# A change to a kernel

A Trainium2 kernel in raw Bass. Each change is traced through the code before it is run; then its result is given, and at the end why.

## The kernel

This version passes the check below. Parts that the changes do not touch are left out, as marked.

~~~python
from contextlib import ExitStack
import concourse.bass as bass
from concourse import mybir
ALU = mybir.AluOpType
ACT = mybir.ActivationFunctionType
F32 = mybir.dt.float32
F32R = mybir.dt.float32r
BF16 = mybir.dt.bfloat16
I32 = mybir.dt.int32
U32 = mybir.dt.uint32
U16 = mybir.dt.uint16
I16 = mybir.dt.int16
AX_X = mybir.AxisListType.X
P = 128
RSQRT_MAGIC = 1597463007.0
TOPK = 2
EXACT = 4096
GNN_EPS = 1e-5
EXPERT_EPS = 1e-6
def gnn_moe_kernel(nc, x, src, dst, img, wf, bf, wi, bi, wa, ba, wn, bn, wim, bim, wap, bap,
                   router, w1, b1, w2, b2, ffn_gamma, ffn_beta,
                   w_self, w_neigh, l1_bias, l1_gamma, l1_beta, out, xf_dram, y_dram):
    N, D = x.shape
    NB = N // P
    DC = D // P
    NJ = N // 512
    JB = 512 // P
    EC = src.shape[1]
    KI, R = img.shape[1], img.shape[2]
    PJ = wf.shape[1]
    PC = PJ // P
    NE, F = w1.shape[0], w1.shape[2]
    FC = F // P
    NCH = (N * TOPK + NE * (P - 1)) // P
    SW = 32
    CT, CW = 4, 32
    RB = R // 2
    NQ = N // CT
    OWN_BANKS = (4, 5, 6, 7)
    AHEAD = 2
    BETA_BANKS = (5, 6, 1, 2, 7, 3, 6, 7, 6, 7, 6, 7)
    GC = 4
    EG = EC // GC
    WIN = 24
    XS = 4
    XG = NJ
    GB = NB // XG
    GROUPS = ((0, 2), (2, 4), (4, 6), (6, 8), (8, 10), (10, 11), (11, 12))
    ROUTE_BANKS = (4, 4, 4, 4, 4, 2, 3)
    XR, TR = 4, 2
    PAIR = 2
    ALU_GROUPS = ((0, 4), (4, 8), (8, 12))
    HB = 8
    assert 3 * EG == 8 * R and R % 3 == 0 and PC == 2 and NCH <= SW and D == 512 and NJ == 3 and NCH == 31
    with ExitStack() as ctx:
        def sb(name, shape, dt=F32):
            return ctx.enter_context(nc.sbuf_tensor(name, shape, dt))
        def sem(name):
            return ctx.enter_context(nc.semaphore(name))
        ps = ctx.enter_context(nc.psum_tensor("ps", [P, 8, 512], F32))
        AX = 0
        AW = AX + NB * D
        AH = AW + NE * DC * F
        AT = AH + NB * D
        AN = AT + NB * D
        def beneath(name, start, size):
            with ExitStack() as place:
                if start:
                    place.enter_context(nc.sbuf_tensor(name + "_before", [P, start], F32))
                return place.enter_context(nc.sbuf_tensor(name, [P, size], F32R))
# ... lines 71 to 76 left out
        def at(start, size):
            return arena[:, start:start + size]
# ... lines 79 to 107 left out
        work_r = beneath("work_r", 0, 6656)
        work = sb("work", [P, 6656])
# ... lines 110 to 118 left out
        OC = 2 * GC
        WW = NB * WIN
        def pair_rows(start, n, pairs):
            return at(start, n * pairs).bitcast(I16).rearrange("p (a n c) -> p a n c", a=pairs, c=2)
        num_win = pair_rows(AH, WW, 1)
        oh_win = [pair_rows(AH + (k + 1) * WW * OC // 2, WW, GC).bitcast(BF16) for k in range(4)]
        oh_lo = [pair_rows((AW, AH - DC * PJ)[k // 2] + (k % 2) * P * OC // 2, P, GC).bitcast(BF16) for k in range(4)]
        assert P * OC == DC * PJ and 5 * WW * OC // 2 <= NB * D and DC * (2 * PJ + 3 * D) <= NE * DC * F
        RA = R + 1
        att_all = work[:, 0:NB * RA].rearrange("p (b r) -> p b r", b=NB)
        att = att_all[:, :, 0:R]
        wa_col = work[:, 0:4 * CW].rearrange("p (m r) -> p m r", m=PC)
        logits_T = at(AN, 2 * NQ).rearrange("p (h n) -> p h n", h=2)
        att_red = work[:, 448:448 + NB]
        att_inv = work[:, 464:464 + NB]
        attT = work[:, 512:512 + N]
        gate_T = work_r[:, 4096:4096 + N]
        xb = work[:, 1024:2048].rearrange("p (b d) -> p b d", b=2)
        xsT = work[:, 2048:3072].rearrange("p (b c n) -> p b c n", b=2, c=DC)
        hbT = work[:, 3584:3584 + 2 * F].rearrange("p (b c n) -> p b c n", b=2, c=FC)
        yt = work[:, 4096:5120].rearrange("p (b d) -> p b d", b=2)
        yu = work[:, 5120:6144].rearrange("p (b d) -> p b d", b=2)
        l1g_row = work[:, 0:D]
        l1b_row = work[:, D:2 * D]
        cfb = [work_r[:, a:a + NB * P].rearrange("p (b n) -> p b n", b=NB) for a in (3584, 3584 + NB * P)]
        cf = [work_r[:, a:a + NB * P].rearrange("p (b n) -> p b n", b=NB) for a in (5120, 2048)]
        into = at(AN + NB * D - N, N)
        hot = work[:, 1024:1024 + 4 * 48].rearrange("p (b c) -> p b c", b=4)
# ... lines 147 to 150 left out
        is_act = work[:, 1408:1408 + 2 * NB].rearrange("p (b k) -> p b k", b=NB)
        nib_i = work[:, 1440:1440 + NB * 3].bitcast(I32).rearrange("p (b c) -> p b c", b=NB)
        val_i = work[:, 1488:1488 + NB].bitcast(I32)
        shift_i = work[:, 1504:1504 + 2 * NB].bitcast(I32).rearrange("p (b k) -> p b k", b=NB)
        shift_f = work[:, 1536:1536 + 2 * NB].rearrange("p (b k) -> p b k", b=NB)
# ... lines 156 to 186 left out
        img_out = work[:, 4608:4608 + D]
# ... lines 188 to 196 left out
        over_bf = sb("over_bf", [P, 1], BF16)
        over = sb("over", [P, 1], I32)
        deg_inv = base_f[:, 0:NB]
        rw_sb = sb("rw_sb", [P, DC, NE])
        logits = sb("logits", [P, NB, NE])
        top_v = sb("top_v", [P, NB, 8])
        top_i = sb("top_i", [P, NB, 8], U32)
        top_f = sb("top_f", [P, TOPK, NB])
        gate_d = sb("gate_d", [P, NB])
        gate_e = sb("gate_e", [P, NB])
        gates = sb("gates", [P, TOPK, NB])
        sel = sb("sel", [P, TOPK, NB, NE])
        sel_bf = sb("sel_bf", [P, (2 * NB - 1) * NE], BF16)
        gate_w = sb("gate_w", [P, 2, NB, NE])
        gate_r = work_r[:, 4096 + N:4096 + N + NB * 4 * NE].rearrange("p (b k e) -> p b k e", b=NB, k=4)
        b1_col = sb("b1_col", [P, NE * FC])
        beta_sb = sb("beta_sb", [4 * NE, D])
        beta_r = sb("beta_r", [4 * NE, D], F32R)
        odd_part = work[:, 4496:4498]
        odd_i = work[:, 4498:4499].bitcast(I32)
        pos = work[:, 5216:5216 + NB * NE].rearrange("p (b e) -> p b e", b=NB)
        pos_t = work[:, 5120:5120 + NB * NE].rearrange("p (b e) -> p b e", b=NB)
        cnt_i = sb("cnt_i", [P, NE], I32)
        cnt_f = sb("cnt_f", [P, NE])
        end_f = sb("end_f", [P, NE])
        off_f = sb("off_f", [P, NE])
        one_f = sb("one_f", [P, NE])
        slot_f = sb("slot_f", [P, TOPK, NB])
        slot_i = sb("slot_i", [P, TOPK, NB], I32)
        slot_hi = sb("slot_hi", [P, TOPK, NB], I32)
        slot_lo = sb("slot_lo", [P, TOPK, NB], I32)
        lo_oh = work[:, 2560:2560 + NB * P].bitcast(BF16).rearrange("p (k b n) -> p k b n", k=TOPK, b=NB)
        hi_oh = work[:, 4096:4096 + NB * 2 * SW].bitcast(BF16).rearrange("p (k b n) -> p k b n", k=TOPK, b=NB)
# ... lines 230 to 245 left out
        gnnw_in = sem("gnnw_in")
        x_again = [sem(f"x_again{g}") for g in range(XG)]
        w1_in = sem("w1_in")
        w2_in = sem("w2_in")
        b1_in = sem("b1_in")
        b2_in = sem("b2_in")
        gamma_in = sem("gamma_in")
        l1w_in = sem("l1w_in")
        xf_out = [sem(f"xf_out{i}") for i in range(XR)]
        img_out_zero = sem("img_out_zero")
        img_out_ps = sem("img_out_ps")
        img_out_ready = sem("img_out_ready")
        g0_ps = sem("g0_ps")
        logits_read = sem("logits_read")
        consts_ready = sem("consts_ready")
        pool_order = sem("pool_order")
        dve_order = sem("dve_order")
        edge_oh = sem("edge_oh")
        edge_oh_used = sem("edge_oh_used")
        pass_out = sem("pass_out")
        src_k_ready = sem("src_k_ready")
        edges_f = sem("edges_f")
        base_ps = sem("base_ps")
        outside_ready = sem("outside_ready")
        outside_ps = sem("outside_ps")
# ... lines 271 to 275 left out
        counts_zero = sem("counts_zero")
        counts_ready = sem("counts_ready")
        scales_ready = sem("scales_ready")
        var_ready = sem("var_ready")
# ... lines 280 to 282 left out
        tr_sb = sem("tr_sb")
# ... lines 284 to 325 left out
        beta_in = sem("beta_in")
# ... lines 327 to 352 left out
        TR_X, TR_ATT = 0, NB
        TR_XF = TR_ATT + NJ
        TR_GATE = TR_XF + NB
# ... lines 356 to 361 left out
        def _(sp):
# ... lines 363 to 378 left out
            sp.wait_ge(img_out_zero, 1)
            sp.dma_start(img_out[R:RA, :], bap.rearrange("(o d) -> o d", o=1)).then_inc(gnnw_in, 16)
            sp.dma_start(rw_sb[:], router.rearrange("(k p) n -> p k n", p=P)).then_inc(gnnw_in, 16)
            sp.dma_start(b1_col[:], b1).then_inc(b1_in, 16)
# ... lines 383 to 389 left out
            for g in range(XG):
                sp.dma_start(x_sb[:, g * GB:(g + 1) * GB, :], xb_dram[:, g * GB:(g + 1) * GB, :]).then_inc(
                    x_again[g], 16)
            sp.wait_ge(h1_ps, DC * NJ)
            sp.dma_start(w1v[:, NE - 1:NE], w1d[:, NE - 1:NE]).then_inc(w1_in, 16)
            sp.wait_ge(out_ps, NB)
# ... lines 396 to 403 left out
            def store(j, b):
                sp.wait_ge(yg_ready, j + 1)
                sp.dma_start(y_dram[bass.ds(j * P, P), :], yu[:, b, :]).then_inc(y_out[b], 16)
# ... lines 407 to 428 left out
        def _(pool):
            pool.memset(counts[:].rearrange("p b n -> p (b n)").bitcast(F32), 0.0).then_inc(counts_zero, 1)
            pool.memset(img_out[0:RA, :], 0.0).then_inc(img_out_zero, 1)
            pool.memset(ident[:], 0.0).then_inc(pool_order, 1)
            pool.memset(before_bf[:], 0.0).then_inc(pool_order, 1)
            pool.memset(row0, 0.0).then_inc(pool_order, 1)
            pool.wait_ge(pool_order, 3)
            pool.memset(row0[0:1, :], 1.0).then_inc(consts_ready, 1)
            pool.affine_select(out=ident[:], in_=ident[:], compare_op=ALU.not_equal, fill=1.0, base=0,
                               pattern=[[-1, P]], channel_multiplier=1).then_inc(consts_ready, 1)
            pool.affine_select(out=before_bf[:], in_=before_bf[:], compare_op=ALU.is_ge, fill=1.0, base=0,
                               pattern=[[-1, P]], channel_multiplier=1).then_inc(consts_ready, 1)
            pool.memset(ones_bf[:], 1.0).then_inc(consts_ready, 1)
            pool.memset(count_max[:], 0.0).then_inc(consts_ready, 1)
            pool.iota(iota_n, pattern=[[1, N]], base=0, channel_multiplier=0).then_inc(consts_ready, 1)
            pool.iota(iota_i[:], pattern=[[1, P]], base=0, channel_multiplier=0).then_inc(consts_ready, 1)
            pool.iota(key_i, pattern=[[0, 3], [1, 16]], base=-32, channel_multiplier=0).then_inc(consts_ready, 1)
            pool.iota(iota_pi[:], pattern=[[1, 1]], base=0, channel_multiplier=1).then_inc(consts_ready, 1)
            def gather(j):
                if j == 0:
                    pool.wait_ge(tok_ready, 2)
                    for i in range(XR):
                        pool.wait_ge(xf_out[i], 16 * NB // XR)
                if j >= XS:
                    pool.wait_ge(xs_ps, j - XS + 1)
                    pool.wait_ge(xb_ready, j - XS + 1)
                pool.indirect_dma_start(out=xs[j % XS], out_offset=None, in_=xf_dram,
                                        in_offset=bass.IndirectOffsetOnAxis(tok[:, j:j + 1], 0)
                                        ).then_inc(xs_in[j % XS], 16)
            def scale(j):
                e = pool.value_load(chunk_e[0:1, j:j + 1], min_val=0, max_val=NE - 1)
                if j == 0:
                    pool.wait_ge(gamma_in, 16)
                pool.wait_ge(yu_ready, j + 1)
                pool.tensor_tensor(yu[:, j % 2, :], yu[:, j % 2, :], gamma_row[:, bass.ds(e * D, D)],
                                   ALU.mult).then_inc(yg_ready, 1)
# ... lines 465 to 490 left out
        def _(pe):
            mm = nc.tensor.matmul
            def turn(t, pieces):
                if t >= 2:
                    pe.wait_ge(tr_sb, t - 1)
                for to, fr in pieces:
                    last = nc.tensor.transpose(to, fr, ident[0:fr.shape[0], 0:fr.shape[0]])
                last.then_inc(tr_ps, 1)
            def turn_rows(t0, rows, n0, b0, b1):
                for b in range(b0, b1):
                    pe.wait_ge(xn_ready, n0 + b + 1)
                    bank = ps[:, 6 + (t0 + b) % 2, :]
                    turn(t0 + b, [(bank[:, c * P:(c + 1) * P], rows[:, b, c * P:(c + 1) * P]) for c in range(DC)])
            pe.wait_ge(consts_ready, 9)
            for j in range(NJ):
                turn_rows(TR_X, xn, 0, j * JB, (j + 1) * JB)
                if j == NJ - 1:
                    pe.wait_ge(edges_f, 1)
                    pe.wait_ge(tr_sb, TR_X + NB)
                    mm(ps[:, 7, 0:EG], row0, dst_f[:, 0:EC:GC], start=True, stop=True).then_inc(base_ps, 1)
                    pe.wait_ge(img_in, 64)
                    for m in range(PC):
# ... lines 513 to 516 left out
                pe.wait_ge(attw_in, 48)
                pe.wait_ge(tr_sb, TR_X + (j + 1) * JB)
                for m in range(PC):
                    t = j * PC + m
# ... lines 521 to 532 left out
            pe.wait_ge(outside_ready, 1)
            mm(ps[:, 7, EG:EG + 1], ones_bf[:], outside_bf[:], start=True, stop=True).then_inc(outside_ps, 1)
            pe.wait_ge(loose_ready, 1)
            pe.wait_ge(proj_sb, PC * NJ)
            pe.wait_ge(wa_spread, 1)
            def logits_part(r, m):
                pe.wait_ge(tanh_sb, PC * r + m + 1)
                h, k = r // RB, r % RB
                for t in range(CT):
                    last = mm(ps[t * CW:(t + 1) * CW, h, 0:NQ], wa_col[:, m, CW - 1 - k:2 * CW - 1 - k],
                              tanh_t[r % 3][:, m, t * NQ:(t + 1) * NQ], start=(k == 0 and m == 0),
                              stop=(k == RB - 1 and m == PC - 1))
                last.then_inc(att_ps, 1)
            def window_chunk(g, pair, q):
                if q % OC == 0:
                    pe.wait_ge(win_oh, pair + 1)
                if q % GC == 0:
                    pe.wait_ge(win_bank_free, g + 1)
                a, c = q % OC // 2, q % 2
                last = mm(ps[:, 2 + (q // GC) % 4, 0:WW], oh_lo[pair % 4][:, a, :, c],
                          oh_win[pair % 4][:, a, :, c], start=(q % GC == 0), stop=(q % GC == GC - 1))
                if q % GC == GC - 1:
                    last.then_inc(win_ps, 1)
# ... lines 556 to 561 left out
            def count_chunk(k, c, b, start, stop):
                pe.wait_ge(edge_oh, k * EC + c + 1)
                for s in range(2):
                    for j in range(NJ):
                        last = mm(ps[:, 2 + s * NJ + j, :], oh_src[:, b, s * P:(s + 1) * P],
                                  oh_dst[:, b, j * 512:(j + 1) * 512], start=start, stop=stop)
                last.then_inc(edge_oh_used, 1)
# ... lines 569 to 589 left out
            for k in range(DC):
                last = mm(ps[0:RA, 6, :], ctx_T[:, k, :], wap_sb[:, k, :], start=(k == 0), stop=(k == DC - 1))
            last.then_inc(img_out_ps, 1)
            pe.wait_ge(win_bank_free, EG + 4)
            for t in range(DC * NJ):
                j, m = t // DC, t % DC
                if t >= 4:
                    pe.wait_ge(h1_sb, t - 3)
                for k in range(DC):
                    last = mm(ps[:, 2 + t % 4, :], wn_sb[:, k, m * P:(m + 1) * P], xT[:, k, j * 512:(j + 1) * 512],
                              start=(k == 0), stop=(k == DC - 1))
                last.then_inc(h1_ps, 1)
            pe.wait_ge(over_flag, 1)
            mm(ps[:, 1, 0:1], ones_bf[:], over_bf[:], start=True, stop=True)
            for d in range(NB):
                last = mm(ps[:, 1, 16 + d:17 + d], into[:, d * P:(d + 1) * P], one_f[:, 0:1], start=True, stop=True)
            last.then_inc(over_ps, 1)
            pe.wait_ge(att_ready, 1)
            pe.wait_ge(img_out_ready, 1)
            for j in range(NJ):
                bank = ps[0:RA, 6 + (TR_ATT + j) % 2, :]
                turn(TR_ATT + j, [(bank[:, i * P:(i + 1) * P], att_all[:, j * JB + i, :]) for i in range(JB)])
            for b in range(NB):
                pe.wait_ge(h1_sb, DC * (b // JB + 1))
                if b < 4:
                    pe.wait_ge(h1_sb, DC * (NJ - 1) + b + 1)
                else:
                    pe.wait_ge(lo_ready, b - 3)
                for k in range(DC):
                    last = mm(ps[:, 2 + b % 4, :], hT[:, k, b * P:(b + 1) * P], wap_sb[:, k, :], start=(k == 0),
                              stop=(k == DC - 1))
                last.then_inc(g0_ps, 1)
            pe.wait_ge(over_ready, 1)
            n_over = pe.value_load(over[0:1, 0:1], min_val=0, max_val=P)
            def message(d):
                bank = ps[:, d % 4, :]
                if d >= 4:
                    pe.wait_ge(out_read, d - 3)
                mm(bank, attT[0:RA, d * P:(d + 1) * P], img_out[0:RA, :], start=True, stop=False)
                for k in range(DC):
                    mm(bank, hT[:, k, d * P:(d + 1) * P], wap_sb[:, DC + k, :], start=False, stop=False)
                pe.wait_ge(cf_ready, d + 1)
                for b in range(NB):
                    if b == NB - 1:
                        with pe.If(n_over > 0):
                            pe.wait_ge(lo_ready, NB)
                            pe.wait_ge(rest_ready, d + 1)
                            for r in range(NB):
                                for rows in (rows_hi, rows_lo[0]):
                                    last = mm(bank, cf_rest0[:, r, :], rows[:, r, :], start=False, stop=False)
                            last.then_inc(rest_used, 1)
                    if d == 0:
                        pe.wait_ge(lo_ready, b + 1)
                    mm(bank, cf[d % 2][:, b, :], rows_hi[:, b, :], start=False, stop=False)
                    last = mm(bank, cf[d % 2][:, b, :], rows_lo[0][:, b, :], start=False, stop=(b == NB - 1))
                last.then_inc(out_ps, 1)
            def turn_group(g0, g1):
                for b in range(g0, g1):
                    pe.wait_ge(xn_ready, NB + b + 1)
                    bank = ps[:, 6 + (TR_XF + b) % 2, :]
                    turn(TR_XF + b, [(bank[:, c * P:(c + 1) * P], xn2[:, b % XR, c * P:(c + 1) * P]) for c in range(DC)])
            def route_group(g0, g1):
                g = [a for a, _ in GROUPS].index(g0)
                if ROUTE_BANKS[g] < 4:
                    pe.wait_ge(out_read, g1)
                elif g > 0:
                    pe.wait_ge(logits_read, g)
                for b in range(g0, g1):
                    pe.wait_ge(tr_sb, TR_XF + b + 1)
                    for k in range(DC):
                        last = mm(ps[:, ROUTE_BANKS[g], b * NE:(b + 1) * NE], xT2[:, b % TR, k, :], rw_sb[:, k, :],
                                  start=(k == 0), stop=(k == DC - 1))
                last.then_inc(router_ps, 1)
            pe.wait_ge(tr_sb, TR_ATT + NJ)
            for d in range(NB):
                message(d)
                if d >= 2 and d % 2 == 0:
                    turn_group(d - 2, d)
                if d >= 3 and d % 2 == 1:
                    route_group(d - 3, d - 1)
            for b in (NB - 2, NB - 1):
                turn_group(b, b + 1)
                route_group(b, b + 1)
            pe.wait_ge(sel_ready, 1)
            for s in range(NB):
                mm(ps[:, 1, 0:NB * NE], before_bf[:] if s == 0 else ones_bf[:],
                   sel_bf[:, (NB - 1 - s) * NE:(2 * NB - 1 - s) * NE], start=(s == 0), stop=(s == NB - 1))
# ... lines 677 to 688 left out
            for j in range(NJ):
                bank = ps[0:4 * NE, 6 + (TR_GATE + j) % 2, :]
                turn(TR_GATE + j, [(bank[:, i * P:(i + 1) * P], gate_r[:, j * JB + i].rearrange(
                    "p k e -> p (k e)").bitcast(F32)) for i in range(JB)])
            pe.wait_ge(tr_sb, TR_GATE + NJ)
            def gate_beta(b0, b1):
                for b in range(b0, b1):
                    if BETA_BANKS[b] in BETA_BANKS[:b]:
                        pe.wait_ge(beta_read, b - BETA_BANKS[:b][::-1].index(BETA_BANKS[b]))
                    mm(ps[:, BETA_BANKS[b], :], gate_T[0:4 * NE, b * P:(b + 1) * P], beta_r[:],
                       start=True, stop=True).then_inc(beta_ps, 1)
            pe.wait_ge(tok_ready, 2)
            gate_beta(0, 6)
            pe.wait_ge(w2_in, 16)
            def turn_tokens(j, u, turns, free):
                b = u % 2
                pe.wait_ge(xs_in[u % XS], 16 * (turns + 1))
                if free is not None:
                    pe.wait_ge(xs_T, free)
                for c in range(DC):
                    last = nc.tensor.transpose(ps[:, 4 + b, c * P:(c + 1) * P], xs[u % XS][:, c * P:(c + 1) * P], ident[:])
                last.then_inc(xs_ps, 1)
            def expert_of(j):
                return pe.value_load(chunk_e[0:1, bass.ds(j, 1)], min_val=0, max_val=NE - 1)
            def hidden(j, b, free):
                pe.wait_ge(w1_taken, j + 1)
                pe.wait_ge(xs_T, j + 1)
                if free is not None:
                    pe.wait_ge(hidT_sb, free)
                for c in range(FC):
                    for k in range(DC):
                        last = mm(ps[:, b, c * P:(c + 1) * P], w1_now[b][:, k * F + c * P:k * F + (c + 1) * P],
                                  xsT[:, b, k, :], start=(k == 0), stop=(k == DC - 1))
                last.then_inc(hid_ps, 1)
            def expert_out(j, b, free):
                e = expert_of(j)
                pe.wait_ge(hidT_sb, j + 1)
                if free is not None:
                    pe.wait_ge(yt_ready, free)
                for k in range(FC):
                    last = mm(ps[:, 2 + b, :], hbT[:, b, k, :], w2_sb[:, bass.ds(e * (FC * D) + k * D, D)],
                              start=(k == 0), stop=(k == FC - 1))
                last.then_inc(y_ps, 1)
            def expert_step(n, u, turns, more=True):
                hidden(n + u, u % 2, n + (u - 1))
                if more:
                    turn_tokens(n + (u + 1), u + 1, turns, n + u)
                expert_out(n + (u - 1), 1 - u % 2, n + (u - 2) if u > 1 else None)
# ... lines 737 to 754 left out
            def neigh(b):
                pe.wait_ge(tr_sb, TR_X3 + b + 1)
                if b >= 4:
                    pe.wait_ge(lo_ready, NB + b - 3)
                for k in range(DC):
                    last = mm(ps[:, b % 4, :], xT[:, k, b * P:(b + 1) * P], wg_sb[:, k, :], start=(k == 0),
                              stop=(k == DC - 1))
                last.then_inc(g_ps, 1)
            def turn_block(b):
                pe.wait_ge(xn_ready, 2 * NB + b + 1)
                bank = ps[:, 6 + (TR_X3 + b) % 2, :]
                turn(TR_X3 + b, [(bank[:, c * P:(c + 1) * P], xn3[:, b % 4, c * P:(c + 1) * P]) for c in range(DC)])
            def own(b):
                if b >= 4:
                    pe.wait_ge(l1_read, b - 3)
                for k in range(DC):
                    last = mm(ps[:, OWN_BANKS[b % 4], :], xT[:, k, b * P:(b + 1) * P], ws_sb[:, k, :], start=(k == 0),
                              stop=(k == DC - 1))
                last.then_inc(own_ps, 1)
# ... lines 774 to 795 left out
            pe.wait_ge(l1w_in, 64)
            pe.wait_ge(tr_sb, TR_X3 + NB)
            for b in range(AHEAD):
                own(b)
# ... lines 800 to 805 left out
        def _(act):
            def evac(to, fr):
                return nc.scalar.activation(to, fr, ACT.Copy)
            def apply_norm(to, fr, b):
                return nc.scalar.activation(to[:, b, :], fr[:, b, :], ACT.Identity, bias=shift[:, b:b + 1],
                                            scale=rstd[:, b:b + 1])
            def turned_out(t0, b, to):
                act.wait_ge(tr_ps, t0 + b + 1)
                evac(to, ps[:, 6 + (t0 + b) % 2, :].rearrange("p (c n) -> p c n", c=DC)).then_inc(tr_sb, 1)
            def roots(n, g0, g1):
                act.wait_ge(var_ready, n + 1)
                nc.scalar.activation(nt_a[:, g0:g1], var_e[:, g0:g1], ACT.Sqrt).then_inc(root_ready, 1)
            def norm_span(j):
                roots(j, j * JB, (j + 1) * JB)
                act.wait_ge(scales_ready, j + 1)
                for b in range(j * JB, (j + 1) * JB):
                    apply_norm(xn, x_sb, b).then_inc(xn_ready, 1)
# ... lines 823 to 832 left out
            act.wait_ge(img_bias_ready, 1)
            act.wait_ge(proj_sb, PC * NJ)
            def tanh_region(r, u, before):
                for m in range(PC):
                    if before is not None:
                        act.wait_ge(att_ps, PC * 3 * before + (PC * u + m + 1))
                    nc.scalar.activation(tanh_t[u][:, m, :], node_proj[:, m, :], ACT.Tanh,
                                         bias=img_bias[:, m, bass.ds(r, 1)]).then_inc(tanh_sb, 1)
# ... lines 841 to 851 left out
            def h1_tile(t):
                j, m = t // DC, t % DC
                act.wait_ge(h1_ps, t + 1)
                nc.scalar.activation(hT[:, m, j * 512:(j + 1) * 512], ps[:, 2 + t % 4, :], ACT.Identity,
                                     bias=bn_sb[:, m:m + 1]).then_inc(h1_sb, 1)
# ... lines 857 to 860 left out
            nc.scalar.activation(att, att, ACT.Exp).then_inc(att_exp, 1)
            for t in range(DC, DC * NJ):
                h1_tile(t)
            def count_tile(d):
                if d >= 2:
                    act.wait_ge(out_ps, d - 1)
                evac(cf[d % 2], counts[:, :, d * P:(d + 1) * P]).then_inc(cf_ready, 1)
            act.wait_ge(counts_ready, 1)
            act.wait_ge(img_out_ps, 1)
            count_tile(0)
            count_tile(1)
            for j in range(NJ):
                t = TR_ATT + j
                act.wait_ge(tr_ps, t + 1)
                evac(attT[0:RA, j * 512:(j + 1) * 512], ps[0:RA, 6 + t % 2, :]).then_inc(tr_sb, 1)
            for b in range(NB):
                act.wait_ge(g0_ps, b + 1)
                evac(rows_hi[:, b, :], ps[:, 2 + b % 4, :]).then_inc(hi_ready, 1)
            def norm_group(g0, g1):
                act.wait_ge(scales_ready, XG + [a for a, _ in GROUPS].index(g0) + 1)
                for b in range(g0, g1):
                    if b >= XR:
                        act.wait_ge(tr_ps, TR_XF + b - XR + 1)
                        act.wait_ge(xf_out[b % XR], 16 * (b // XR))
                    nc.scalar.activation(xn2[:, b % XR, :], x_sb[:, b, :], ACT.Identity, bias=shift[:, b:b + 1],
                                         scale=rstd[:, b:b + 1]).then_inc(xn_ready, 1)
                for b in range(g0, g1):
                    act.wait_ge(xn_ready, NB + b + 1)
                    act.dma_start(xf_blocks[:, b, :], xn2[:, b % XR, :]).then_inc(xf_out[b % XR], 16)
            def turned_group(g0, g1):
                for b in range(g0, g1):
                    if b >= TR:
                        g = [a for a, _ in GROUPS].index((b - TR) // 2 * 2 if b - TR < NB - 2 else b - TR)
                        act.wait_ge(router_ps, g + 1)
                    turned_out(TR_XF, b, xT2[:, b % TR])
# ... lines 896 to 907 left out
            def tokens_out(j, b, free):
                act.wait_ge(xs_ps, j + 1)
                if free is not None:
                    act.wait_ge(hid_ps, free)
                evac(xsT[:, b], ps[:, 4 + b, :].rearrange("p (c n) -> p c n", c=DC)).then_inc(xs_T, 1)
            def hidden_out(j, b, free):
                e = act.value_load(chunk_e[0:1, bass.ds(j, 1)], min_val=0, max_val=NE - 1)
                act.wait_ge(hid_ps, j + 1)
                if free is not None:
                    act.wait_ge(y_ps, free)
                for c in range(FC):
                    last = nc.scalar.activation(hbT[:, b, c, :], ps[:, b, c * P:(c + 1) * P], ACT.Relu,
                                                bias=b1_col[:, bass.ds(e * FC + c, 1)])
                last.then_inc(hidT_sb, 1)
            def root(j, b):
                act.wait_ge(yv_ready, j + 1)
                nc.scalar.activation(e_mv[:, b, 3:4], e_mv[:, b, 2:3], ACT.Sqrt).then_inc(sd_ready, 1)
            def take_w1(j, b, free):
                e = act.value_load(chunk_e[0:1, bass.ds(j, 1)], min_val=0, max_val=NE - 1)
                if free is not None:
                    act.wait_ge(hid_ps, free)
                evac(w1_now[b], w1_sb[:, bass.ds(e * (DC * F), DC * F)]).then_inc(w1_taken, 1)
            def step(n, u, more=2):
                hidden_out(n + u, u % 2, n + (u - 1))
                if more > 0:
                    tokens_out(n + (u + 1), 1 - u % 2, n + u)
                if more > 1:
                    take_w1(n + (u + 2), u % 2, n + (u + 1))
                root(n + (u - 1), 1 - u % 2)
# ... lines 937 to 941 left out
            for j in range(NJ):
                t = TR_GATE + j
                act.wait_ge(tr_ps, t + 1)
                evac(gate_T[0:4 * NE, j * 512:(j + 1) * 512], ps[0:4 * NE, 6 + t % 2, :]).then_inc(tr_sb, 1)
            tokens_out(0, 0, None)
            act.wait_ge(b1_in, 16)
# ... lines 948 to 962 left out
            def norm_pair(g):
                roots(XG + g, PAIR * g, PAIR * (g + 1))
                act.wait_ge(scales_ready, n0 + g + 1)
                for b in range(PAIR * g, PAIR * (g + 1)):
                    if b >= 4:
                        act.wait_ge(tr_ps, TR_X3 + b - 3)
                    nc.scalar.activation(xn3[:, b % 4, :], x_sb[:, b, :], ACT.Identity, bias=shift[:, b:b + 1],
                                         scale=rstd[:, b:b + 1]).then_inc(xn_ready, 1)
            def high_part(b):
                act.wait_ge(g_ps, b + 1)
                evac(rows_hi[:, b, :], ps[:, b % 4, :]).then_inc(hi_ready, 1)
            def count_block(d):
                if d >= 2:
                    act.wait_ge(l1_ps, d - 1)
                evac(cfb[d % 2], counts[:, :, d * P:(d + 1) * P]).then_inc(cfb_ready, 1)
# ... lines 978 to 1003 left out
        def _(dve):
            order = [0]
            v = nc.vector
            def link(ins):
                order[0] += 1
                ins.then_inc(dve_order, 1)
                dve.wait_ge(dve_order, order[0])
            def newton(to, var, tmp):
                link(v.tensor_tensor(tmp, to, to, ALU.mult))
                link(v.scalar_tensor_tensor(out=tmp, in0=tmp, scalar=-0.5, in1=var, op0=ALU.mult, op1=ALU.mult))
                link(v.scalar_tensor_tensor(out=to, in0=tmp, scalar=1.5, in1=to, op0=ALU.add, op1=ALU.mult))
            def rsqrt(to, var, tmp):
                link(v.tensor_scalar(tmp.bitcast(I32), var.bitcast(I32), 1, None, ALU.logical_shift_right))
                link(v.tensor_scalar(to.bitcast(I32), tmp.bitcast(I32), -1.0, RSQRT_MAGIC, ALU.mult, ALU.add))
                for _ in range(3):
                    newton(to, var, tmp)
            roots = [0]
            def row_scales(g0, g1, act_root=False):
                for b in range(g0, g1):
                    last = v.bn_aggr(mv[:, b, :], stats[:, b, :])
# ... lines 1024 to 1034 left out
                v.scalar_tensor_tensor(out=shift[:, g0:g1], in0=mv[:, g0:g1, 0], scalar=-1.0, in1=rstd[:, g0:g1],
                                       op0=ALU.mult, op1=ALU.mult).then_inc(scales_ready, 1)
            def row_norms(g0, g1, act_root=False):
                for b in range(g0, g1):
                    last = v.bn_stats(stats[:, b, :], x_sb[:, b, :])
                link(last)
                row_scales(g0, g1, act_root)
# ... lines 1042 to 1070 left out
            def window_rows(pair, k):
                for to, n, of in ((oh_lo[k], P, lo_16), (oh_win[k], WW, win_16)):
                    pairs = of[:, bass.ds(OC * pair, OC)].rearrange("p (a c) -> p a c", c=2)
                    last = v.tensor_tensor(to, num_win[:, :, 0:n, :].to_broadcast([P, GC, n, 2]),
                                           pairs.unsqueeze(2).to_broadcast([P, GC, n, 2]), ALU.is_equal)
                last.then_inc(win_oh, 1)
            def window_add(g, u):
                base = dve.value_load(base_i[0:1, bass.ds(g, 1)], min_val=0, max_val=N - WIN)
                dve.wait_ge(win_ps, g + 1)
                dve.wait_ge(win_bank_free, g + 4)
                at_base = counts[:, :, bass.ds(base, WIN)]
                v.tensor_tensor(at_base, at_base, ps[:, 2 + u % 4, 0:WW].rearrange("p (b w) -> p b w", w=WIN),
                                ALU.add).then_inc(win_bank_free, 1)
# ... lines 1084 to 1096 left out
            dve.wait_ge(counts_zero, 1)
            dve.wait_ge(proj_sb, PC * NJ)
            v.memset(nt_b[:, 0:1], 0.0).then_inc(win_bank_free, 4)
            dve.wait_ge(num_ready, 1)
            window_rows(0, 0)
            window_rows(1, 1)
            def window_turn(i, more=True):
                for u in range(8):
                    if u % 2 == 0 and (more or u < 4):
                        window_rows(4 * i + (u // 2 + 2), (u // 2 + 2) % 4)
                    window_add(8 * i + u, u)
# ... lines 1108 to 1111 left out
            def edge_rows(k, c, b):
                v.tensor_scalar(oh_src[:, b, :], iota_n[:, 0:2 * P], src_k[:, bass.ds(c, 1)], None, ALU.is_equal)
                v.tensor_scalar(oh_dst[:, b, :], iota_n, dst_f[:, bass.ds(c, 1)], None,
                                ALU.is_equal).then_inc(edge_oh, 1)
            n_loose = dve.value_load(loose[0:1, 0:1], min_val=0, max_val=P)
            with dve.If(n_loose > 0):
# ... lines 1118 to 1133 left out
                dve.wait_ge(pass_out, NB // 2)
            v.memset(nt_b[:, 0:1], 0.0).then_inc(counts_ready, 1)
            dve.wait_ge(gnnw_in, 96)
            v.tensor_copy(ctx_T[:, :, R], bim_sb[:]).then_inc(img_ctx_ready, 1)
            dve.wait_ge(attw_in, 48)
            dve.wait_ge(logits_turned, 1)
            v.memset(att_all[:, :, R:RA], 1.0)
            att_of = att.rearrange("p (t c) r -> p t c r", t=CT)
            for h in range(2):
                rows = ps[:, h, 0:NQ].rearrange("p (c t r) -> p t c r", c=NQ // P, t=CT)
                last = v.tensor_scalar(att_of[:, :, :, h * RB:(h + 1) * RB], rows[:, :, :, 0:RB], ba_sb[:, 0:1], None,
                                       ALU.add)
            link(last)
            link(v.tensor_reduce(att_red, att, AX_X, ALU.max))
            v.tensor_tensor(att, att, att_red.unsqueeze(2).to_broadcast([P, NB, R]),
                            ALU.subtract).then_inc(att_shift, 1)
            dve.wait_ge(img_out_ps, 1)
            v.tensor_tensor(img_out[0:RA, :], img_out[0:RA, :], ps[0:RA, 6, :], ALU.add).then_inc(img_out_ready, 1)
            dve.wait_ge(counts_ready, 1)
            link(v.tensor_reduce(into, counts[:].rearrange("p b n -> p n b"), AX_X, ALU.add))
            link(v.tensor_reduce(count_max[:], into, AX_X, ALU.max))
            v.tensor_scalar(over_bf[:], count_max[:], float(EXACT), None, ALU.is_gt).then_inc(over_flag, 1)
            dve.wait_ge(att_exp, 1)
            link(v.tensor_reduce(att_red, att, AX_X, ALU.add))
            link(v.reciprocal(att_inv, att_red))
            v.tensor_tensor(att, att, att_inv.unsqueeze(2).to_broadcast([P, NB, R]),
                            ALU.mult).then_inc(att_ready, 1)
            dve.wait_ge(over_ps, 1)
            v.tensor_copy(over[:], ps[:, 1, 0:1]).then_inc(over_ready, 1)
            link(v.tensor_scalar(deg_inv, ps[:, 1, 16:16 + NB], 1.0, None, ALU.max))
            v.reciprocal(deg_inv, deg_inv)
            def rest_tile(d):
                with dve.If(n_over > 0):
                    dve.wait_ge(cf_ready, d + 1)
                    if d >= 1:
                        dve.wait_ge(rest_used, d)
                    v.tensor_tensor(cf_rest0, counts[:, :, d * P:(d + 1) * P], cf[d % 2].bitcast(F32),
                                    ALU.subtract).then_inc(rest_ready, 1)
            for b in range(NB):
                dve.wait_ge(hi_ready, b + 1)
                v.tensor_tensor(rows_lo[0][:, b, :], ps[:, 2 + b % 4, :], rows_hi[:, b, :].bitcast(F32),
                                ALU.subtract).then_inc(lo_ready, 1)
            dve.wait_ge(over_ready, 1)
            n_over = dve.value_load(over[0:1, 0:1], min_val=0, max_val=P)
            rest_tile(0)
            dve.wait_ge(beta_in, 64)
            v.tensor_scalar(odd_i, iota_pi[:], NE.bit_length() - 1, 1, ALU.logical_shift_right, ALU.bitwise_and)
            link(v.tensor_copy(beta_r[:], beta_sb[:]))
            v.tensor_copy(odd_part[:, 0:1], odd_i)
            link(v.tensor_tensor(beta_sb[:], beta_sb[:], beta_r[:].bitcast(F32), ALU.subtract))
            v.tensor_scalar(odd_part[:, 1:2], odd_part[:, 0:1], -1.0, 1.0, ALU.mult, ALU.add)
            link(v.tensor_scalar(beta_sb[:], beta_sb[:], odd_part[0:4 * NE, 0:1], None, ALU.mult))
            v.scalar_tensor_tensor(out=beta_r[:], in0=beta_r[:].bitcast(F32), scalar=odd_part[0:4 * NE, 1:2],
                                   in1=beta_sb[:], op0=ALU.mult, op1=ALU.add).then_inc(beta_ready, 1)
            v.tensor_copy(iota_b, iota_f[:])
# ... lines 1189 to 1280 left out
            def shifted(b0, b1):
                for b in range(b0, b1):
                    dve.wait_ge(beta_ps, b + 1)
                    v.tensor_tensor(x_sb[:, b, :], x_sb[:, b, :], ps[:, BETA_BANKS[b], :],
                                    ALU.add).then_inc(beta_read, 1)
            shifted(0, 6)
            def residual(j, b):
                dve.wait_ge(y_ps, j + 1)
                dve.wait_ge(xb_ready, j + 1)
                v.tensor_tensor(yt[:, b, :], ps[:, 2 + b, :], xb[:, b, :], ALU.add).then_inc(yt_ready, 1)
                dve.wait_ge(yt_ready, j + 1)
                v.bn_stats(e_stats[:, b, :], yt[:, b, :]).then_inc(es_ready, 1)
                dve.wait_ge(es_ready, j + 1)
                v.memset(nt_b[:, 0:1], 0.0)
                v.bn_aggr(e_mv[:, b, 0:2], e_stats[:, b, :]).then_inc(em_ready, 1)
                dve.wait_ge(em_ready, j + 1)
                v.tensor_scalar(e_mv[:, b, 2:3], e_mv[:, b, 1:2], EXPERT_EPS, None, ALU.add).then_inc(yv_ready, 1)
            def scaled(j, b, half):
# ... lines 1299 to 1310 left out
                v.tensor_scalar(yu[:, b, :], yt[:, b, :], e_mv[:, b, 0:1], e_mv[:, b, 7:8],
                                ALU.subtract, ALU.mult).then_inc(yu_ready, 1)
            shifted(6, NB)
            residual(0, 0)
# ... lines 1315 to 1328 left out
            def low_part(b):
                dve.wait_ge(hi_ready, NB + b + 1)
                v.tensor_tensor(rows_lo[1][:, b, :], ps[:, b % 4, :], rows_hi[:, b, :].bitcast(F32),
                                ALU.subtract).then_inc(lo_ready, 1)
            for g in range(NB // PAIR):
                g0, g1 = PAIR * g, PAIR * (g + 1)
# ... lines 1335 to 1380 left out
            def rest_block(d):
                with dve.If(n_over > 0):
                    dve.wait_ge(cfb_ready, d + 1)
                    if d >= 1:
                        dve.wait_ge(rest1_used, d)
                    v.tensor_tensor(cf_rest1, counts[:, :, d * P:(d + 1) * P], cfb[d % 2].bitcast(F32),
                                    ALU.subtract).then_inc(rest1_ready, 1)
            def sum_block(b):
                h = hn[:, b % HB, :]
                dve.wait_ge(own_ps, b + 1)
                link(v.tensor_tensor(h, ps[:, OWN_BANKS[b % 4], :], row_bias[:], ALU.add))
                dve.wait_ge(l1_ps, b + 1)
                v.scalar_tensor_tensor(out=h, in0=ps[:, b % 4, :], scalar=deg_inv[:, b:b + 1], in1=h,
                                       op0=ALU.mult, op1=ALU.add).then_inc(l1_read, 1)
                dve.wait_ge(l1_read, b + 1)
                if b + 1 < NB:
                    rest_block(b + 1)
                return v.bn_stats(stats[:, b, :], h)
            def mark(ins):
                order[0] += 1
                ins.then_inc(dve_order, 1)
                return order[0]
# ... lines 1403 to 1442 left out
_OUTS = [((1536, 512), 'float32')]
def kernel(**inputs):
# ... lines 1445 to 1448 left out
    def cols(a):
        return np.asarray(a).reshape(-1, 128).T
# ... lines 1451 to 1469 left out
    for name, a in laid.items():
        a = np.ascontiguousarray(a)
        arrays[f"in_{name}_dram"] = a
        args.append(nc.dram_tensor(f"in_{name}_dram", a.shape, mb.dt.from_np(a.dtype), kind="ExternalInput").ap())
    for i, (shape, dtype) in enumerate(_OUTS):
        dt = mb.dt.from_np(np.dtype(dtype))
        args.append(nc.dram_tensor(f"out_{i}_dram", shape, dt, kind="ExternalOutput").ap())
    args.append(nc.dram_tensor("tokens_dram", (1536, 512), mb.dt.float32, kind="Internal").ap())
    args.append(nc.dram_tensor("expert_rows_dram", (31 * 128, 512), mb.dt.float32, kind="Internal").ap())
# ... lines 1479 to 1482 left out
~~~

## The check

Each version is built for the chip and then run in the instruction-level simulator with its race detector on. The run must end, and the outputs must be finite and agree with the reference within bounds. A version can fail by a data race, a semaphore race, a deadlock, NaN or inf, wrong values, a read of memory that it has not written, or a refusal by the build. The simulator fills memory that was never written with NaN and refuses most reads of bytes that still belong to an earlier tile.

## Change 1, to the kernel above

~~~diff
--- before.py
+++ after.py
@@ -131,7 +131,9 @@
         logits_T = at(AN, 2 * NQ).rearrange("p (h n) -> p h n", h=2)
         att_red = work[:, 448:448 + NB]
         att_inv = work[:, 464:464 + NB]
-        attT = work[:, 512:512 + N]
+        RU = 64
+        attT = work_r[:, 512:512 + N]
+        img_r = work_r[:, 3584:3584 + 2 * D].rearrange("p (k d) -> p k d", k=2)
         gate_T = work_r[:, 4096:4096 + N]
         xb = work[:, 1024:2048].rearrange("p (b d) -> p b d", b=2)
         xsT = work[:, 2048:3072].rearrange("p (b c n) -> p b c n", b=2, c=DC)
@@ -212,8 +214,8 @@
         b1_col = sb("b1_col", [P, NE * FC])
         beta_sb = sb("beta_sb", [4 * NE, D])
         beta_r = sb("beta_r", [4 * NE, D], F32R)
-        odd_part = work[:, 4496:4498]
-        odd_i = work[:, 4498:4499].bitcast(I32)
+        odd_part = work[:, 480:482]
+        odd_i = work[:, 482:483].bitcast(I32)
         pos = work[:, 5216:5216 + NB * NE].rearrange("p (b e) -> p b e", b=NB)
         pos_t = work[:, 5120:5120 + NB * NE].rearrange("p (b e) -> p b e", b=NB)
         cnt_i = sb("cnt_i", [P, NE], I32)
@@ -255,6 +257,8 @@
         img_out_zero = sem("img_out_zero")
         img_out_ps = sem("img_out_ps")
         img_out_ready = sem("img_out_ready")
+        pads_zero = sem("pads_zero")
+        att_lo = sem("att_lo")
         g0_ps = sem("g0_ps")
         logits_read = sem("logits_read")
         consts_ready = sem("consts_ready")
@@ -444,6 +448,9 @@
             pool.iota(iota_i[:], pattern=[[1, P]], base=0, channel_multiplier=0).then_inc(consts_ready, 1)
             pool.iota(key_i, pattern=[[0, 3], [1, 16]], base=-32, channel_multiplier=0).then_inc(consts_ready, 1)
             pool.iota(iota_pi[:], pattern=[[1, 1]], base=0, channel_multiplier=1).then_inc(consts_ready, 1)
+            pool.wait_ge(counts_ready, 1)
+            pool.memset(work_r[32:RU, 512:512 + N].bitcast(F32), 0.0).then_inc(pads_zero, 1)
+            pool.memset(work_r[32:RU, 3584:3584 + 2 * D].bitcast(F32), 0.0).then_inc(pads_zero, 1)
             def gather(j):
                 if j == 0:
                     pool.wait_ge(tok_ready, 2)
@@ -607,6 +614,8 @@
             pe.wait_ge(att_ready, 1)
             pe.wait_ge(img_out_ready, 1)
             for j in range(NJ):
+                if j >= 2:
+                    pe.wait_ge(att_lo, j - 1)
                 bank = ps[0:RA, 6 + (TR_ATT + j) % 2, :]
                 turn(TR_ATT + j, [(bank[:, i * P:(i + 1) * P], att_all[:, j * JB + i, :]) for i in range(JB)])
             for b in range(NB):
@@ -625,7 +634,8 @@
                 bank = ps[:, d % 4, :]
                 if d >= 4:
                     pe.wait_ge(out_read, d - 3)
-                mm(bank, attT[0:RA, d * P:(d + 1) * P], img_out[0:RA, :], start=True, stop=False)
+                for k in range(2):
+                    mm(bank, attT[0:RU + RA, d * P:(d + 1) * P], img_r[0:RU + RA, k, :], start=(k == 0), stop=False)
                 for k in range(DC):
                     mm(bank, hT[:, k, d * P:(d + 1) * P], wap_sb[:, DC + k, :], start=False, stop=False)
                 pe.wait_ge(cf_ready, d + 1)
@@ -661,6 +671,7 @@
                                   start=(k == 0), stop=(k == DC - 1))
                 last.then_inc(router_ps, 1)
             pe.wait_ge(tr_sb, TR_ATT + NJ)
+            pe.wait_ge(att_lo, NJ)
             for d in range(NB):
                 message(d)
                 if d >= 2 and d % 2 == 0:
@@ -872,6 +883,7 @@
             for j in range(NJ):
                 t = TR_ATT + j
                 act.wait_ge(tr_ps, t + 1)
+                act.wait_ge(pads_zero, 2)
                 evac(attT[0:RA, j * 512:(j + 1) * 512], ps[0:RA, 6 + t % 2, :]).then_inc(tr_sb, 1)
             for b in range(NB):
                 act.wait_ge(g0_ps, b + 1)
@@ -1148,7 +1160,15 @@
             v.tensor_tensor(att, att, att_red.unsqueeze(2).to_broadcast([P, NB, R]),
                             ALU.subtract).then_inc(att_shift, 1)
             dve.wait_ge(img_out_ps, 1)
-            v.tensor_tensor(img_out[0:RA, :], img_out[0:RA, :], ps[0:RA, 6, :], ALU.add).then_inc(img_out_ready, 1)
+            link(v.tensor_tensor(img_out[0:RA, :], img_out[0:RA, :], ps[0:RA, 6, :], ALU.add))
+            dve.wait_ge(pads_zero, 2)
+            for to in (0, RU):
+                last = v.tensor_copy(img_r[to:to + RA, 0, :], img_out[0:RA, :])
+            link(last)
+            for to in (0, RU):
+                last = v.tensor_tensor(img_r[to:to + RA, 1, :], img_out[0:RA, :], img_r[0:RA, 0, :].bitcast(F32),
+                                       ALU.subtract)
+            last.then_inc(img_out_ready, 1)
             dve.wait_ge(counts_ready, 1)
             link(v.tensor_reduce(into, counts[:].rearrange("p b n -> p n b"), AX_X, ALU.add))
             link(v.tensor_reduce(count_max[:], into, AX_X, ALU.max))
@@ -1169,6 +1189,11 @@
                         dve.wait_ge(rest_used, d)
                     v.tensor_tensor(cf_rest0, counts[:, :, d * P:(d + 1) * P], cf[d % 2].bitcast(F32),
                                     ALU.subtract).then_inc(rest_ready, 1)
+            for j in range(NJ):
+                t = TR_ATT + j
+                dve.wait_ge(tr_sb, t + 1)
+                v.tensor_tensor(attT[RU:RU + RA, j * 512:(j + 1) * 512], ps[0:RA, 6 + t % 2, :],
+                                attT[0:RA, j * 512:(j + 1) * 512].bitcast(F32), ALU.subtract).then_inc(att_lo, 1)
             for b in range(NB):
                 dve.wait_ge(hi_ready, b + 1)
                 v.tensor_tensor(rows_lo[0][:, b, :], ps[:, 2 + b % 4, :], rows_hi[:, b, :].bitcast(F32),
~~~

### Trace

1. Hunks in order.
 - Views: `attT` moves from `work` to `work_r` at 512:512+N. `img_r` is new at `work_r` 3584:4608. `RU = 64`.
 - `odd_part`/`odd_i` move from 4496:4499 to 480:483.
 - Semaphores `pads_zero` and `att_lo` are added.
 - Pool: a wait on `counts_ready`, then two memsets of rows 32:64.
 - PE: a wait on `att_lo` for turn j=2, two matmuls over K = RU+RA in `message`, and a wait on `att_lo` NJ.
 - ACT: a wait on `pads_zero` 2 before each attT evacuation.
 - DVE: `img_out` sum linked, two copies and two subtracts into `img_r`, `img_out_ready` moved to the last one, and a three-trip `attT` low-part loop reading banks 6/7.

2. Sizes. NB=12 and N=1536. `att_all` takes NB*RA columns below `att_red` at 448, so RA is at most 37. NCH=31 gives (3072 + 127*NE)//128 = 31, which fits NE=8. R is not printed, but it is divisible by 3 and even for `RB = R // 2`; R=36 gives RA=37, att 0:444 and EG=96. With RA=37, `RU + RA` = 101, within 128 partitions. A smaller RA above 31 also joins the pads without a hole at row 32. Could RA be under 32? Then rows RA:32 would be unwritten. The old map places `att_red` at 448, just above 12*37=444, and `3 * EG == 8 * R` with R=36 gives EG=96; R=30 would give EG=80, RA=31 and one hole at row 31. The printed lines do not settle R exactly, but 448 points to 36.

3. Columns. attT 512:2048, cf[1] 2048:3584, img_r 3584:4608, img_out 4608:5120, cf[0] 5120:6656. They abut without overlap. `work_r` is placed beneath `work` at start 0 with the same size, so both names address the same bytes. `odd_part` at 480:483 lies after att_inv 464:476 and before 512. `l1g_row` covers 480, but its neighbour `l1b_row` overlaps attT, so its load belongs after the last message; its exact issue line is left out. Message 4 needs `out_read` 1, which DVE gives after the beta block in its program, so `out_ps` 12 implies that the odd values are finished with.

4. Who writes every byte the new matmul reads? attT rows 0:37 come from ACT evacuation, rows 32:64 from Pool zeros, rows 64:101 from the DVE subtract. Rows 32:36 are written by both Pool and ACT: `act.wait_ge(pads_zero, 2)` puts ACT second. img_r rows 32:64, both k, come from Pool (2*D columns), rows 0:37 and 64:101 from DVE after `dve.wait_ge(pads_zero, 2)`. Rows 37:63 remain zero. No NaN enters the contraction.

5. Arithmetic. k=0: (hi+lo of att)*hi of img. k=1: (hi+lo)*lo of img. The sum is the full product. `start=(k == 0)` opens the group once; k=1 and all later matmuls accumulate. The low part for both row copies subtracts `img_r[0:RA, 0]`, which holds the rounded value. Each operand is 512 columns or fewer, one bank. Values hold.

6. Operand legality. Memset at start partition 32 spans 32 rows. DVE writes at start 64 span 37 rows. The `img_r` subtract has both SBUF inputs starting at partition 0, so the Trainium skill's hang for two SBUF inputs in different quadrants (VectorE: DVE Perf Modes) does not arise. The attT subtract has one PSUM and one SBUF input; only one is from PSUM, as required. Pool touches SBUF only. Matmul operands both start at partition 0 and are both F32R. The memsets write through `.bitcast(F32)`, the form `counts` already uses; zero has no rounding to lose. Whether the builder objects to an F32 producer is not stated, though exact zeros give it little cause.

7. DVE ordering. The img_out sum is linked before the copies read it. Copies: two instructions, the second linked. Is the first, rows 0:37, complete then? VectorE's queue is strict FIFO, and the link's wait follows an increment on the later instruction, which completes after the earlier one. The subtracts then read rows 0:37. `img_out_ready` sits on the last subtract, so it covers both subtracts and both copies; PE waits for it before any message.

8. PSUM banks 6 and 7. TR_ATT=12: j=0 bank 6, j=1 bank 7, j=2 bank 6. ACT evacuates j=0 and raises `tr_sb` to 13; DVE waits 13, reads bank 6, `att_lo`=1. Meanwhile ACT may read bank 7 for j=1, another bank. PE j=2 waits `att_lo` 1 and `tr_sb` 13 before writing bank 6. DVE j=1 waits `tr_sb` 14, j=2 waits 15. Next bank 6/7 writers are TR_XF turns at d=2, after `pe.wait_ge(att_lo, NJ)`. The image sum's read of bank 6 ends before `img_out_ready`, which precedes turn j=0. No collision.

9. Could the new waits close a cycle? DVE reaches the low loop after `over_ps`, and PE issues over_ps before the attention turns. PE j=2 needs att_lo 1; DVE needs tr_sb 13, from ACT, which needs tr_ps 13 and pads_zero 2. ACT has already passed counts_ready, img_out_ps and count_tile 0 and 1. PE's g0 for b=4 needs `lo_ready` 1; DVE gives that after low trip 2, which needs turn j=2, issued before g0. The chain runs forward. Pool needs `counts_ready`, raised by DVE before it waits for pads_zero. Pool's constants (nine increments) precede the new wait; `gather(0)` follows and needs `tok_ready`, much later. Pool's body at 465 to 490 is left out; the printed gathers and scales do not feed counts.

10. Is the early Pool write safe against old tenants? Formerly ACT wrote attT only at transposition, rows 0:37. Now Pool writes rows 32:64 after `counts_ready`, and img_r sits in 3584:4608 while messages run. DVE's own reads for windows and edge rows precede counts_ready. PE window reads precede via `win_ps`, and the loose path waits on `pass_out`. A buffer read by ACT, such as `node_proj`, would need its last tanh ordered before counts_ready; its placement and the PE interleaving are left out. `wa_col` is 0:128, `logits_T` is in the arena. Printed occupants of 3584:4608 (`hbT`, `yt`, `gate_T`, `hi_oh`, `lo_oh`, `cfb`) belong to routing or later, after the messages; the route output gates them, and the last message precedes the last route group on PE. `odd_part`, the one printed tenant in the beta block, was moved.

11. Weighing. No printed line yields a fault. The riskiest new access is Pool's early memset over 512:2048 and 3584:4608; `pool.wait_ge(counts_ready, 1)` closes it against the printed tenants, while left-out tenants keep some doubt. The second is the shared read of banks 6/7, closed by `tr_sb` and `att_lo`. The forecast is that the version passes.

Verdict before the run: it passes the check (chance of passing: 72 in 100).

### Result

The version passed the check.

## Why change 1 passed

A near version failed with a data race:

~~~text
RaceCondition: Single-core race (core 0)
WRITE(work) without proper synchronization with prior op READ(work_r) which is PE instruction #927, but this WRITE is only synchronized with PE instructions through #925.
Prior Instruction I-3111 :  PE Matmult out=[dt.float32@ps_set:[[4096, 128], [1, 512]]] in=[dt.float32r@work_r_set+4096:[[6656, 101], [1, 512]], dt.float32r@work_r_set+512:[[6656, 101], [1, 128]]] start_tensor_calc=False stop_tensor_calc=False tile_size=(128, 128) tile_position=(0, 0) 
[cut]
~~~

From that version to this one:

~~~diff
--- before.py
+++ after.py
@@ -215,6 +215,6 @@
         beta_sb = sb("beta_sb", [4 * NE, D])
         beta_r = sb("beta_r", [4 * NE, D], F32R)
-        odd_part = work[:, 4496:4498]
-        odd_i = work[:, 4498:4499].bitcast(I32)
+        odd_part = work[:, 480:482]
+        odd_i = work[:, 482:483].bitcast(I32)
         pos = work[:, 5216:5216 + NB * NE].rearrange("p (b e) -> p b e", b=NB)
         pos_t = work[:, 5120:5120 + NB * NE].rearrange("p (b e) -> p b e", b=NB)
~~~

`message` now reads both halves of `img_r`, columns 3584:4608, on `RU + RA` partitions. DVE's beta block runs in the same period: it passes `over_ready` and `beta_in`, and neither orders it after a message. Any scratch it writes must therefore lie outside the message operands. `odd_part = work[:, 480:482]` and `odd_i = work[:, 482:483]` do: they sit past `att_inv` (464:476) and before `attT` (512).

The near version kept them at 4496:4499, inside the k=1 half (4096:4608), as its columns 400 to 402. The message's operands, `work_r_set+4096` with 101 partitions and `work_r_set+512`, are message 0, k=1, PE #927. The unnamed write is likely `v.tensor_scalar(odd_i, ...)`, first of the three. "Only synchronized ... through #925" fits the wait on `hi_ready` 12: #925 is likely the last g0 matmul, before the two message matmuls.

In the kernel before change 1 the address was safe from the messages: their image operand was `img_out` at 4608:5120 and `attT` ended at 2048.

The rule is from the message and the code: a write needs an order after an earlier read of the same bytes, under either name, `work` or `work_r`. On a chip the engines are equally unordered, so stray values could enter the low image rows (not run).

The trace in hindsight. The forecast was right. Steps 3 and 10 touch the deciding place: the map puts 480:483 clear of `img_r`, and step 10 notes that `odd_part` "was moved". Neither says that the beta block runs unordered beside the messages, and step 11 names Pool's memset as the riskiest access instead, so the reason is reached only in part.

Step 4 is off by one twice in slice form: "Rows 32:36" is 32:37, and "Rows 37:63" is 37:64 for RA=37.

Step 2 infers RA=37 from 448 and leaves R=30 open; the near version's message settles it, since its 101 partitions are `RU + RA` with `RU = 64`, so RA is 37 and row 31 is written. Step 3 rests on left-out `out_read` increments, step 10 on left-out tenants. The pass settles, for the build and simulator, the F32 memset feeding F32R operands, and those tenants on the paths that this run executed.

To carry over. When a change moves a matmul operand into a shared buffer, list every small scratch view aliased to those columns, under both names, and check whether its writer is ordered before the operand is filled or after the matmul's reads, or lies outside them.
